# A change to a kernel

A Trainium2 kernel in raw Bass. Each change is traced through the code before it is run; then its result is given, and at the end why.

## The inputs

The reference program's inputs, by name, type and shape:

~~~text
x: float32 [6250, 256]
src: int32 [106250]
dst: int32 [106250]
L0_gnn_W1: float32 [256, 256]
L0_gnn_b1: float32 [256]
L0_gnn_W2: float32 [256, 256]
L0_gnn_b2: float32 [256]
L0_mix_Wq: float32 [256, 256]
L0_mix_Wkv: float32 [512, 256]
L0_mix_Wproj: float32 [256, 256]
L0_mix_bproj: float32 [256]
L0_ffn_router_w: float32 [32, 256]
L0_ffn_router_b: float32 [32]
L0_ffn_W1: float32 [32, 256, 64]
L0_ffn_b1: float32 [32, 64]
L0_ffn_W2: float32 [32, 64, 256]
L0_ffn_b2: float32 [32, 256]
~~~

## The kernel

This version passes the check below. Parts that the changes do not touch are left out, as marked.

~~~python
from contextlib import ExitStack
import concourse.bass as bass
from concourse import mybir
ALU = mybir.AluOpType
ACT = mybir.ActivationFunctionType
F32 = mybir.dt.float32
I32 = mybir.dt.int32
# ... lines 8 to 14 stand in the diff
G = NS // 2
PASS = 5
# ... lines 17 to 22 stand in the diff
    eng.wait_ge(sem, value)
def run(eng, n, stages, peel=4):
    lag = max(l for l, _ in stages)
    half = (n - peel) // 2
    def static(step):
        for l, work in stages:
            if 0 <= step - l < n:
                work(step - l, (step - l) % 2)
    for step in range(peel):
        static(step)
    with eng.Fori(0, half) as i:
        for u in range(2):
            for l, work in stages:
                work(i * 2 + (peel + u - l), (peel + u - l) % 2)
    for step in range(peel + 2 * half, n + lag):
        static(step)
def gps_layer(nc, x, src, dst, wkv, wyz, wq, wproj, bias3, rw, rb, w1, b1, w2, b2, out):
    y_table = nc.dram_tensor("y_table", [N, D], F32).ap()
    with ExitStack() as ctx:
        def sb(name, shape, dt=F32):
            return ctx.enter_context(nc.sbuf_tensor(name, shape, dt))
# ... lines 44 to 163 stand in the diff
            sp.dma_start(w2_sb, w2.rearrange("(j p) d -> p j d", p=128)).then_inc(s_f, 16)
            sp.dma_start(rw_sb[:], rw.rearrange("(c p) o -> p c o", p=128)).then_inc(s_f, 16)
            sp.dma_start(rb_sb[:], rb.rearrange("n -> () n").to_broadcast([128, NE])).then_inc(s_f, 16)
            sp.dma_start(b1_sb[:], b1).then_inc(s_f, 16)
            sp.dma_start(b2_sb[:], b2).then_inc(s_f, 16)
            for k in range(5):
                sp.wait_ge(f_y, 10 * (k + 1))
                for a, b in HALVES:
                    sp.dma_start(o_v[a:b, 10 * k:10 * k + 10], x_sb[a:b, 10 * k:10 * k + 10]).then_inc(f_out, 16)
# ... lines 173 to 197 stand in the diff
                gp.tensor_scalar(ve[:, par:par + 1], mv[:, par, 1:2], EPS, None, ALU.add).then_inc(p_ve, 1)
                gp.wait_ge(p_ve, s + 1)
                gp.tensor_tensor(rs[:, par:par + 1], ve[:, par:par + 1], mhalf[0:NB], ALU.pow).then_inc(v_rs, 1)
                gp.wait_ge(v_xn, s + 1)
# ... lines 202 to 248 stand in the diff
                act.copy(xt[:, par], ps[:, par, 0:250].rearrange("p (c n) -> p c n", c=2)).then_inc(a_xt, 1)
                act.copy(xnT[:, :, bass.ds(s * NB, NB)], ps[:, par, 0:250].rearrange("p (c n) -> p c n", c=2)).then_inc(a_xt2, 1)
            def kv_act(s, par):
                act.wait_ge(pe_kv, s + 1)
# ... lines 253 to 259 left out
                act.activation(kx[:, par], km[:, par], ACT.Exp).then_inc(a_kx, 1)
            run(act, NS, [(0, xt_copy), (1, kv_act)])
            def q_exp(g, par):
                act.wait_ge(v_qm, g + 1)
# ... lines 264 to 269 stand in the diff
                act.wait_ge(f_h, g * JH)
                act.wait_ge(f_lg, g * 2)
                act.copy(xfT[:].rearrange("p c t n -> p (c t n)"), ps[:, 0, 0:500]).then_inc(f_xt, 1)
                act.wait_ge(f_ot, g + 1)
                act.copy(oeT[:].rearrange("p t n -> p (t n)"), ps[0:NE, 1, 0:250]).then_inc(f_os, 1)
                act.wait_ge(f_o, g * 2)
                for j in range(JH):
                    act.wait_ge(f_h, g * JH + j + 1)
                    act.activation(hs[:, j, :], ps[:, 2 + j % 2, 0:250], ACT.Relu, bias=b1_sb[:, j:j + 1]).then_inc(f_hs, 1)
            with act.Fori(0, G) as g:
# ... lines 280 to 286 stand in the diff
                wait(pe, a_xt2, s - 1)
                for c in range(2):
                    mm = pe.transpose(ps[:, par, c * NB:(c + 1) * NB], xn[:, par, c * 128:(c + 1) * 128], ident[0:NB, 0:NB])
                mm.then_inc(pe_tr, 1)
            def kvyz(s, par):
# ... lines 292 to 299 left out
                for c in range(2):
                    mm = pe.matmul(ps[0:NB, 4 + par, :], xt[:, par, c, :], wyz_sb[:, c, :], start=(c == 0), stop=(c == 1))
                mm.then_inc(pe_yz, 1)
            def context(s, par):
                pe.wait_ge(v_kf, s + 1)
                pe.wait_ge(a_v, s + 1)
                for c in range(2):
                    mm = pe.matmul(ps[:, 6 + c, 0:129], kf[:, par, c * 128:(c + 1) * 128], vv[:, par, c * 129:(c + 1) * 129],
                                   start=False, stop=False, skip_group_check=True) if not (isinstance(s, int) and s in (0, NS - 1)) else \
                        pe.matmul(ps[:, 6 + c, 0:129], kf[:, par, c * 128:(c + 1) * 128], vv[:, par, c * 129:(c + 1) * 129],
# ... lines 310 to 316 stand in the diff
            pe.wait_ge(v_ct, 1)
            for c in range(2):
                mm = pe.matmul(ps[:, 1, c * 256:(c + 1) * 256], cbdT[:, c, :], wp_sb[:, c, :], start=True, stop=True)
            mm.then_inc(pe_m, 1)
# ... lines 321 to 337 left out
            def att(g, par):
                pe.wait_ge(v_qs, g + 1)
                wait(pe, v_at, g - 1)
                for t in range(2):
                    for o in range(2):
                        mm = pe.matmul(ps[0:NB, 6 + par, t * 256:(t + 1) * 256],
                                       qs[par][:, o * 250 + t * NB:o * 250 + (t + 1) * NB], msb[:, o, :],
                                       start=(o == 0), stop=(o == 1))
# ... lines 346 to 351 stand in the diff
                    pe.wait_ge(v_oh, it * UN + k + 1)
                    for c in range(PASS):
                        mm = pe.matmul(ps[0:NB, c, 0:D + 1], oneh[:, k % 2, c * NB:(c + 1) * NB], grow[:, k, :],
# ... lines 355 to 368 stand in the diff
                for c in range(2):
                    for t in range(2):
                        mm = pe.transpose(ps[:, 0, c * 250 + t * NB:c * 250 + (t + 1) * NB], fxf[:, t, c * 128:(c + 1) * 128],
                                          ident[0:NB, 0:NB])
                mm.then_inc(f_tr, 1)
                pe.wait_ge(f_xt, g + 1)
                for t in range(2):
                    for c in range(2):
                        mm = pe.matmul(ps[0:NB, 1, t * NE:(t + 1) * NE], xfT[:, c, t, :], rw_sb[:, c, :], start=(c == 0), stop=(c == 1))
# ... lines 378 to 392 left out
                for t in range(2):
                    for j in range(JH):
                        pe.matmul(ps[0:NB, 4 + t, 0:D], hs[:, j, t * NB:(t + 1) * NB], w2_sb[:, j, :], start=(j == 0), stop=False)
                    pe.matmul(ps[0:NB, 4 + t, 0:D], oeT[:, t, :], b2_sb[:], start=False, stop=True).then_inc(f_o, 1)
            with pe.Fori(0, G) as g:
# ... lines 398 to 405 stand in the diff
            v.tensor_tensor(bias[:], biast[:], bias_sb[:, 2], ALU.add).then_inc(v_bias, 1)
            v.wait_ge(s_in, 32)
            def norm(s, par):
                wait(v, v_rs, s - 1)
# ... lines 410 to 418 left out
            def kv_dve(s, par):
# ... lines 420 to 423 left out
                v.wait_ge(p_b, s + 1)
                v.tensor_tensor(x_sb[:, s, :], x_sb[:, s, :], ps[0:NB, 4 + par, 256:512], ALU.add).then_inc(v_base, 1)
                v.wait_ge(a_kx, s + 1)
                wait(v, pe_cx, s - 1)
# ... lines 428 to 440 stand in the diff
            v.tensor_copy(msb[:].rearrange("p c n -> p (c n)"), ps[:, 1, :]).then_inc(v_m, 1)
            def q_min(g, par):
                v.wait_ge(pe_q, g + 1)
                wait(v, a_qx, g - 1)
# ... lines 445 to 448 left out
            def q_scale(g, par):
# ... lines 450 to 454 left out
                wait(v, pe_at, g - 1)
                v.tensor_tensor(qs[par], qf[par], qm2[par], ALU.mult).then_inc(v_qs, 1)
            def base(g, par):
                v.wait_ge(pe_at, g + 1)
# ... lines 459 to 502 stand in the diff
                    v.bn_aggr(fmv[:, t], fst[:, t]).then_inc(f_ag, 1)
                    v.wait_ge(f_ag, s + 1)
                    v.wait_ge(f_rs, s + 1)
# ... lines 506 to 553 left out
~~~

## The check

Each version is built for the chip and then run in the instruction-level simulator with its race detector on. The run must end, and the outputs must be finite and agree with the reference within bounds. A version can fail by a data race, a semaphore race, a deadlock, NaN or inf, wrong values, a read of memory that it has not written, or a refusal by the build. The simulator fills memory that was never written with NaN and refuses most reads of bytes that still belong to an earlier tile.

## Change 1, to the kernel above

~~~diff
--- before.py
+++ after.py
@@ -8,7 +8,15 @@
 U32 = mybir.dt.uint32
 N, D = 6250, 256
 NB, NS = 125, 50
-E, EC = 106250, 832
+E = 106250
+GC = 15
+NG = 56
+GE = 128 * GC
+EC = NG * GC
+NI = NS // 2
+NW = NI * GC
+QP = NG // 2
+RING = 4
 HEADS, DH = 8, 32
 NE, H = 32, 64
 JH = NE * H // 128
@@ -17,6 +25,8 @@
 UN = 8
 EPS = 1e-5
 BIG = 1e30
+BF16 = mybir.dt.bfloat16
+F32R = mybir.dt.float32r
 def wait(eng, sem, value):
     if isinstance(value, int) and value <= 0:
         return
@@ -44,120 +54,170 @@
         def sem(name):
             return ctx.enter_context(nc.semaphore(name))
         ps = ctx.enter_context(nc.psum_tensor("ps", [128, 8, 512], F32))
-        arena = sb("arena", [128, 6000])
-        def part(at, p, *shape):
-            size = 1
-            for k in shape:
-                size *= k
-            names = [f"a{k}" for k in range(len(shape))]
-            flat = arena[0:p, at:at + size]
-            if len(shape) == 1:
-                return flat
-            return flat.rearrange(f"p ({' '.join(names)}) -> p {' '.join(names)}", **{m: k for m, k in zip(names, shape)})
         x_sb = sb("x_sb", [NB, NS, D])
-        agg_sb = sb("agg_sb", [NB, NS, D + 1])
-        xnT = sb("xnT", [128, 2, N])
-        wkv_sb = part(0, 128, 2, 2 * D)
-        wyz_sb = part(1024, 128, 2, 2 * D)
-        wq_sb = sb("wq_sb", [128, 2, D])
-        wp_sb = sb("wp_sb", [128, 2, D])
-        bias_sb = sb("bias_sb", [128, 3, D])
-        bias = sb("bias", [128, D])
-        biast = sb("biast", [128, D])
+        routed = sb("routed", [128, 2, NI, NG])
         ident = sb("ident", [128, 128])
-        st = sb("st", [NB, 2, 6])
-        mv = sb("mv", [NB, 2, 2])
-        rs = sb("rs", [NB, 2])
-        ve = sb("ve", [NB, 2])
         mhalf = sb("mhalf", [128, 1])
-        xn = part(2048, NB, 2, D)
-        xt = part(2560, 128, 2, 2, NB)
-        km = part(3060, NB, 2, D)
-        kx = part(3572, NB, 2, D)
-        kf = part(4084, NB, 2, D)
-        vv = part(4596, NB, 2, D + 2)
-        cx = sb("cx", [128, 2, 129])
-        cbd = sb("cbd", [128, 2, 128])
-        cbdT = sb("cbdT", [128, 2, 128])
-        hmask = sb("hmask", [128, 128])
-        hm0 = sb("hm0", [128, 128])
-        ksb = sb("ksb", [128, 2, 128])
-        msb = sb("msb", [128, 2, D])
-        src_i = sb("src_i", [128, EC], I32)
-        dst_i = sb("dst_i", [128, EC], I32)
-        srcf = src_i[:, :].bitcast(F32)
-        nodes = sb("nodes", [128, PASS, NB])
-        ixb = sb("ixb", [128, 2, UN // 2], U32)
-        grow = part(0, 128, UN, D + 1)
-        oneh = part(2056, 128, 2, PASS * NB)
+        iota_b = sb("iota_b", [128, 256], BF16)
+        window_ix = sb("window_ix", [128, NG], U32)
+        fits = sb("fits", [1, 1], I32)
+        phase = ExitStack()
+        def pb(name, shape, dt=F32):
+            return phase.enter_context(nc.sbuf_tensor(name, shape, dt))[:]
+        src_i = pb("src_i", [128, EC], I32)
+        dst_i = pb("dst_i", [128, EC], I32)
+        sf, df, tf = pb("sf", [128, EC]), pb("df", [128, EC]), pb("tf", [128, EC])
+        bi = pb("bi", [128, EC], I32)
+        bf, tile_f, blk, vs, vd = (pb(n, [128, EC]) for n in ("bf", "tile_f", "blk", "vs", "vd"))
+        valid = pb("valid", [128, EC])
+        base_f = pb("base_f", [128, NG])
+        pcol = pb("pcol", [128, 1])
+        win_f = pb("win_f", [128, NG])
+        iota_i = pb("iota_i", [128, NI])
+        iota_r = pb("iota_r", [128, 128], BF16)
+        restart = pb("restart", [128, NW], BF16)
+        before = pb("before", [128, 128], BF16)
+        ident_b = pb("ident_b", [128, 128], BF16)
+        ones_f = pb("ones_f", [128, 128])
+        ohI = [pb(f"ohI{k}", [128, NW], BF16) for k in range(2)]
+        pre = [pb(f"pre{k}", [128, NW], BF16) for k in range(2)]
+        prod = [pb(f"prod{k}", [128, NW]) for k in range(2)]
+        vals = [pb(f"vals{k}", [128, GC, 2, NI], BF16) for k in range(2)]
+        ohr = [pb(f"ohr{k}", [128, GC, 128], BF16) for k in range(2)]
+        rank = pb("rank", [128, EC])
+        top = pb("top", [128, 4])
+        good = pb("good", [128, 4])
+        phase.close()
+        agg_sb = pb("agg_sb", [NB, NS, D + 1])
+        xnT = pb("xnT", [128, 2, N])
+        wkv_sb = pb("wkv_sb", [128, 2, 2 * D])
+        wyz_sb = pb("wyz_sb", [128, 2, 2 * D])
+        wq_sb = pb("wq_sb", [128, 2, D])
+        wp_sb = pb("wp_sb", [128, 2, D])
+        bias_sb = pb("bias_sb", [128, 3, D])
+        bias = pb("bias", [128, D])
+        biast = pb("biast", [128, D])
+        st = pb("st", [NB, 2, 6])
+        mv = pb("mv", [NB, 2, 2])
+        rs = pb("rs", [NB, 2])
+        ve = pb("ve", [NB, 2])
+        xn = pb("xn", [NB, 2, D])
+        xt = pb("xt", [128, 2, 2, NB])
+        km = pb("km", [NB, 2, D])
+        kx = km
+        kf = pb("kf", [NB, 2, D])
+        vv = pb("vv", [NB, 2, D + 2])
+        cx = pb("cx", [128, 2, 129])
+        cbd = pb("cbd", [128, 2, 128])
+        cbdT = pb("cbdT", [128, 2, 128])
+        hmask = pb("hmask", [128, 128])
+        hm0 = pb("hm0", [128, 128])
+        ksb = pb("ksb", [128, 2, 128])
+        msb = pb("msb", [128, 2, D])
+        qm = [pb(f"qm{k}", [128, 500])[:] for k in range(2)]
+        qx = qm
+        dn = [pb(f"dn{k}", [128, 500])[:] for k in range(2)]
+        qm2 = dn
+        qf = [pb(f"qf{k}", [128, 500])[:] for k in range(2)]
+        qs = [wkv_sb[:, k, 0:500] for k in range(2)]
+        phase.close()
+        y_hi = pb("y_hi", [128, NG, D + 2], F32R)
+        y_lo = pb("y_lo", [128, NG, D], F32R)
+        raw = pb("raw", [128, 4, D])
+        wix = pb("wix", [128, 2, 4], U32)
+        cnt_T = [pb(f"cnt_T{k}", [128, 2, 2, 128], F32R) for k in range(2)]
+        oht = pb("oht", [128, RING, 2, 128], BF16)
+        ohs = pb("ohs", [128, RING, 2, 256], BF16)
+        cm = pb("cm", [NB, 2])
+        cr = pb("cr", [NB, 2])
+        phase.close()
+        agg2 = pb("agg2", [NB, NS, D + 1])
+        src2 = pb("src2", [128, EC], I32)
+        dst2 = pb("dst2", [128, EC], I32)
+        srcf = pb("srcf", [128, EC])
+        nodes = pb("nodes", [128, PASS, NB])
+        ixb = pb("ixb", [128, 2, UN // 2], U32)
+        grow = pb("grow", [128, UN, D + 1])
+        oneh = pb("oneh", [128, 2, PASS * NB])
+        rc = pb("rc", [NB, NS])
+        rc0 = pb("rc0", [NB, NS])
+        phase.close()
+        w1_sb = pb("w1_sb", [128, 2, NE * H])
+        w2_sb = pb("w2_sb", [128, JH, D])
+        hs = pb("hs", [128, JH, 250])
+        off0 = pb("off0", [NE, NE * H])
+        rw_sb = pb("rw_sb", [128, 2, NE])
+        rb_sb = pb("rb_sb", [128, NE])
+        b1_sb = pb("b1_sb", [128, JH])
+        b2_sb = pb("b2_sb", [NE, D])
+        iota_e = pb("iota_e", [128, NE])
+        xfT = pb("xfT", [128, 2, 2, NB])
+        lg = pb("lg", [NB, 2, NE])
+        mx = pb("mx", [NB, 2, 8])
+        mi = pb("mi", [NB, 2, 8], U32)
+        mf = pb("mf", [NB, 2, 1])
+        oe = pb("oe", [NB, 2, NE])
+        oeT = pb("oeT", [NE, 2, NB])
+        fst = pb("fst", [NB, 2, 6])
+        fmv = pb("fmv", [NB, 2, 2])
+        frs = pb("frs", [NB, 2])
+        fve = pb("fve", [NB, 2])
+        fxf = pb("fxf", [NB, 2, D])
+        phase.close()
         s_in, s_w, s_id, s_c = sem("s_in"), sem("s_w"), sem("s_id"), sem("s_c")
         v_bias, v_st, v_ag, v_rs, v_xn = sem("v_bias"), sem("v_st"), sem("v_ag"), sem("v_rs"), sem("v_xn")
         p_b, pe_tr, a_xt, a_xt2, pe_kv, pe_yz = sem("p_b"), sem("pe_tr"), sem("a_xt"), sem("a_xt2"), sem("pe_kv"), sem("pe_yz")
         v_km, a_kx, v_kf, a_v, a_y, v_base, pe_cx = (sem(n) for n in ("v_km", "a_kx", "v_kf", "a_v", "a_y", "v_base", "pe_cx"))
-        y_out, v_cx, v_cm, pe_ct, v_ct, pe_m, v_m = (sem(n) for n in ("y_out", "v_cx", "v_cm", "pe_ct", "v_ct", "pe_m", "v_m"))
+        y_out, v_cx, v_bd, pe_ct, v_ct, pe_m, v_m = (sem(n) for n in ("y_out", "v_cx", "v_bd", "pe_ct", "v_ct", "pe_m", "v_m"))
         pe_q, v_qm, a_qx, v_qf, pe_dn, v_dn, v_rc, v_qs, pe_at, v_at = (sem(n) for n in (
             "pe_q", "v_qm", "a_qx", "v_qf", "pe_dn", "v_dn", "v_rc", "v_qs", "pe_at", "v_at"))
         s_e, v_e, p_ix, p_z, v_sub, v_oh, pe_e, pe_pass, v_agg = (sem(n) for n in (
             "s_e", "v_e", "p_ix", "p_z", "v_sub", "v_oh", "pe_e", "pe_pass", "v_agg"))
         g_in = [sem(f"g_in{k}") for k in range(UN)]
-        s_f, p_ve = sem("s_f"), sem("p_ve")
+        s_f, p_ve, p_k = sem("s_f"), sem("p_ve"), sem("p_k")
         f_c, f_rc, f_x1, f_st, f_ag, f_rs, f_xf = (sem(n) for n in ("f_c", "f_rc", "f_x1", "f_st", "f_ag", "f_rs", "f_xf"))
         f_tr, f_xt, f_lg, f_lb, f_mx, f_ix, f_if, f_oh, f_ot, f_os, f_h, f_hs, f_o, f_r, f_y = (sem(n) for n in (
             "f_tr", "f_xt", "f_lg", "f_lb", "f_mx", "f_ix", "f_if", "f_oh", "f_ot", "f_os", "f_h", "f_hs", "f_o", "f_r", "f_y"))
         f_out = sem("f_out")
         alone_v, alone_gp = sem("alone_v"), sem("alone_gp")
-        xnT_flat = xnT[:, :, :].rearrange("p a b -> p (a b)")
-        w1_sb = xnT_flat[:, 0:2 * NE * H].rearrange("p (c j) -> p c j", c=2)
-        w2_sb = xnT_flat[:, 4096:4096 + JH * D].rearrange("p (j d) -> p j d", j=JH)
-        hs = xnT_flat[:, 8192:8192 + JH * 250].rearrange("p (j n) -> p j n", j=JH)
-        rw_sb = sb("rw_sb", [128, 2, NE])
-        rb_sb = sb("rb_sb", [128, NE])
-        b1_sb = sb("b1_sb", [128, JH])
-        b2_sb = sb("b2_sb", [NE, D])
-        off0 = part(3306, NE, NE * H)
-        iota_e = sb("iota_e", [128, NE])
-        rc = sb("rc", [NB, NS])
-        rc0 = sb("rc0", [NB, NS])
-        xfT = sb("xfT", [128, 2, 2, NB])
-        lg = sb("lg", [NB, 2, NE])
-        mx = sb("mx", [NB, 2, 8])
-        mi = sb("mi", [NB, 2, 8], U32)
-        mf = sb("mf", [NB, 2, 1])
-        oe = sb("oe", [NB, 2, NE])
-        oeT = sb("oeT", [NE, 2, NB])
-        fst = sb("fst", [NB, 2, 6])
-        fmv = sb("fmv", [NB, 2, 2])
-        frs = sb("frs", [NB, 2])
-        fxf = sb("fxf", [NB, 2, D])
-        qm = [part(0 + 500 * k, 128, 500) for k in range(2)]
-        qx = [part(1000 + 500 * k, 128, 500) for k in range(2)]
-        qf = [part(2000 + 500 * k, 128, 500) for k in range(2)]
-        dn = [part(3000 + 500 * k, 128, 500) for k in range(2)]
-        qs = [part(4000 + 500 * k, 128, 500) for k in range(2)]
-        qm2 = [part(5000 + 500 * k, 128, 500) for k in range(2)]
+        r_ld, r_pad, r_v, pe_base, r_fit, pe_fit = (sem(n) for n in ("r_ld", "r_pad", "r_v", "pe_base", "r_fit", "pe_fit"))
+        r_oh, r_pre, pe_rk, r_prod, r_r, r_ohr, p_val, pe_rt, a_rv, r_ready = (sem(n) for n in (
+            "r_oh", "r_pre", "pe_rk", "r_prod", "r_r", "r_ohr", "p_val", "pe_rt", "a_rv", "r_ready"))
+        w_ix, a_hi, v_lo, v_o, pe_a, a_cn, pe_d, v_cm, v_cr, v_ev, x1_ready = (sem(n) for n in (
+            "w_ix", "a_hi", "v_lo", "v_o", "pe_a", "a_cn", "pe_d", "w_cm", "w_cr", "v_ev", "x1_ready"))
+        p_one, b_rc, b_x1, q_c = sem("p_one"), sem("b_rc"), sem("b_x1"), sem("q_c")
+        w_in = [sem(f"w_in{k}") for k in range(4)]
         x_v = x.rearrange("(b s) d -> b s d", s=NS)
         y_v = y_table.rearrange("(b s) d -> b s d", s=NS)
         o_v = out.rearrange("(b s) d -> b s d", s=NS)
         HALVES = ((0, 112), (112, NB))
         block = ctx.enter_context(nc.Block())
+        def load_edges(eng, t_src, t_dst, done):
+            last = E - (NG - 1) * GE
+            rows = last // GC
+            for t, w in ((t_src, src), (t_dst, dst)):
+                eng.dma_start(t[:, 0:(NG - 1) * GC].rearrange("p (g c) -> p g c", c=GC),
+                              w[0:(NG - 1) * GE].rearrange("(g p c) -> p g c", p=128, c=GC)).then_inc(done, 16)
+                eng.dma_start(t[0:rows, (NG - 1) * GC:EC],
+                              w[(NG - 1) * GE:(NG - 1) * GE + rows * GC].rearrange("(p c) -> p c", c=GC)).then_inc(done, 16)
+                eng.dma_start(t[rows:rows + 1, (NG - 1) * GC:(NG - 1) * GC + last - rows * GC],
+                              w[(NG - 1) * GE + rows * GC:E].rearrange("(p c) -> p c", p=1)).then_inc(done, 16)
         @block.sync
         def _(sp):
+            sp.wait_ge(r_pad, 2)
+            load_edges(sp, src_i, dst_i, r_ld)
             for a, b in HALVES:
                 sp.dma_start(x_sb[a:b], x_v[a:b]).then_inc(s_in, 16)
+            sp.wait_ge(r_fit, 1)
+            sp.wait_ge(a_rv, NG)
             for k, (t, w) in enumerate(((wkv_sb, wkv), (wyz_sb, wyz), (wq_sb, wq), (wp_sb, wproj))):
                 sp.dma_start(t[:], w.rearrange("(c p) o -> p c o", p=128)).then_inc(s_w, 16)
             sp.dma_start(bias_sb[:], bias3.rearrange("a d -> () a d").to_broadcast([128, 3, D])).then_inc(s_w, 16)
-            full = E // EC
-            sp.wait_ge(v_e, 2)
-            for t, w in ((src_i, src), (dst_i, dst)):
-                sp.dma_start(t[0:full], w[0:full * EC].rearrange("(p c) -> p c", c=EC)).then_inc(s_e, 16)
-                sp.dma_start(t[full:full + 1, 0:E - full * EC],
-                             w[full * EC:E].rearrange("(p c) -> p c", p=1)).then_inc(s_e, 16)
             for k in range(5):
                 sp.wait_ge(a_y, 10 * (k + 1))
                 for a, b in HALVES:
                     sp.dma_start(y_v[a:b, 10 * k:10 * k + 10], agg_sb[a:b, 10 * k:10 * k + 10, 0:D]).then_inc(y_out, 16)
-            sp.wait_ge(pe_q, G)
+            sp.wait_ge(x1_ready, 1)
             for c in range(2):
                 sp.dma_start(w1_sb[:, c].rearrange("p (e h) -> p e h", e=NE),
                              w1[:, c * 128:(c + 1) * 128].rearrange("e p h -> p e h")).then_inc(s_f, 16)
@@ -173,25 +233,44 @@
             sp.wait_ge(f_out, 160)
         @block.gpsimd
         def _(gp):
-            gp.memset(ident[:], 0.0).then_inc(s_id, 1)
+            gp.memset(src_i[:], -1).then_inc(r_pad, 1)
+            gp.memset(dst_i[:], 0).then_inc(r_pad, 1)
+            gp.memset(ident[:], 0.0).then_inc(q_c, 1)
+            gp.memset(ident_b[:], 0.0).then_inc(q_c, 1)
+            gp.memset(before[:], 1.0).then_inc(q_c, 1)
+            gp.memset(ones_f[:], 1.0).then_inc(q_c, 1)
+            gp.memset(restart[:], 1.0).then_inc(q_c, 1)
+            gp.memset(mhalf[:], -0.5).then_inc(q_c, 1)
+            gp.wait_ge(q_c, 6)
+            for m in (ident, ident_b):
+                gp.affine_select(out=m[:], in_=m[:], compare_op=ALU.not_equal, fill=1.0, base=0,
+                                 pattern=[[-1, 128]], channel_multiplier=1).then_inc(q_c, 1)
+            gp.affine_select(out=before[:], in_=before[:], compare_op=ALU.is_gt, fill=0.0, base=0,
+                             pattern=[[1, 128]], channel_multiplier=-1).then_inc(q_c, 1)
+            gp.memset(restart[:].rearrange("p (i c) -> p i c", c=GC)[:, :, 0:1], 0.0).then_inc(q_c, 1)
+            for t, pattern, base, mult in ((iota_b, [[1, 256]], 1, 0), (iota_r, [[1, 128]], 0, 0),
+                                           (iota_i, [[1, NI]], 0, 0), (pcol, [[1, 1]], 0, 1)):
+                gp.iota(t[:], pattern, base=base, channel_multiplier=mult, allow_small_or_imprecise_dtypes=True).then_inc(q_c, 1)
+            def values(g, par):
+                gp.wait_ge(r_oh, g + 1)
+                wait(gp, pe_rt, g - 1)
+                hot = ohI[par][:].rearrange("p (i c) -> p c i", c=GC)
+                for k, t in enumerate((vd, vs)):
+                    col = t[:, bass.ds(g * GC, GC)].rearrange("p (c a) -> p c a", a=1).to_broadcast([128, GC, NI])
+                    gp.tensor_tensor(vals[par][:, :, k, :], hot, col, ALU.mult).then_inc(p_val, 1)
+            run(gp, NG, [(0, values)])
+            gp.wait_ge(r_fit, 1)
+            gp.wait_ge(a_rv, NG)
             gp.memset(hm0[:], 1.0).then_inc(s_id, 1)
+            gp.memset(vv[:], 1.0).then_inc(s_id, 1)
             gp.wait_ge(s_id, 2)
-            gp.affine_select(out=ident[:], in_=ident[:], compare_op=ALU.not_equal, fill=1.0, base=0,
-                             pattern=[[-1, 128]], channel_multiplier=1).then_inc(s_id, 1)
             gp.affine_select(out=hm0[:].rearrange("p (a b) -> p a b", b=DH), in_=hm0[:].rearrange("p (a b) -> p a b", b=DH),
                              compare_op=ALU.is_ge, fill=0.0, base=0,
                              pattern=[[-DH, 128 // DH], [0, DH]], channel_multiplier=1).then_inc(s_id, 1)
-            gp.wait_ge(s_id, 4)
+            gp.wait_ge(s_id, 3)
             gp.affine_select(out=hmask[:].rearrange("p (a b) -> p a b", b=DH), in_=hm0[:].rearrange("p (a b) -> p a b", b=DH),
                              compare_op=ALU.is_ge, fill=0.0, base=DH - 1,
                              pattern=[[DH, 128 // DH], [0, DH]], channel_multiplier=-1).then_inc(s_id, 1)
-            gp.iota(nodes[:], [[1, PASS], [NS, NB]], base=0, channel_multiplier=0,
-                    allow_small_or_imprecise_dtypes=True).then_inc(s_id, 1)
-            gp.iota(iota_e[:], [[1, NE]], base=0, channel_multiplier=0,
-                    allow_small_or_imprecise_dtypes=True).then_inc(s_id, 1)
-            gp.memset(vv[:], 1.0).then_inc(s_id, 1)
-            gp.memset(mhalf[:], -0.5).then_inc(s_id, 1)
-            gp.wait_ge(s_id, 9)
             def add_bias(s, par):
                 gp.wait_ge(v_ag, s + 1)
                 gp.sem_inc(alone_gp, 1)
@@ -202,47 +281,73 @@
                 gp.tensor_tensor(x_sb[:, s, :], x_sb[:, s, :], bias[0:NB], ALU.add).then_inc(p_b, 1)
             gp.wait_ge(v_bias, 2)
             run(gp, NS, [(0, add_bias)])
-            gp.wait_ge(s_e, 64)
             gp.wait_ge(y_out, 160)
             gp.wait_ge(v_at, G)
-            gp.memset(grow[:], 1.0).then_inc(s_c, 1)
-            gp.memset(off0[:], 0.0).then_inc(s_c, 1)
-            gp.wait_ge(s_c, 2)
+            fast = gp.value_load(fits[0:1, 0:1], min_val=0, max_val=1)
+            with gp.If(fast == 1):
+                gp.memset(y_hi[:, :, D:D + 2].bitcast(F32), 1.0).then_inc(p_one, 1)
+                with gp.Fori(0, NG // 4) as j:
+                    gp.tensor_copy(wix[:, 0, :], window_ix[:, bass.ds(j * 4, 4)]).then_inc(w_ix, 1)
+                    gp.wait_ge(w_ix, j + 1)
+                    for k in range(4):
+                        gp.wait_ge(v_lo, j * 4)
+                        gp.sem_inc(alone_gp, 1)
+                        gp.indirect_dma_start(raw[:, k, :], None, y_table,
+                                              bass.IndirectOffsetOnAxis(ap=wix[:, 0, k:k + 1], axis=0)).then_inc(w_in[k], 16)
+            with gp.If(fast == 0):
+                gp.memset(src2[:], -1).then_inc(s_c, 1)
+                gp.memset(dst2[:], 0).then_inc(s_c, 1)
+                gp.memset(grow[:], 1.0).then_inc(s_c, 1)
+                gp.iota(nodes[:], [[1, PASS], [NS, NB]], base=0, channel_multiplier=0,
+                        allow_small_or_imprecise_dtypes=True).then_inc(s_c, 1)
+                gp.wait_ge(s_c, 4)
+                load_edges(gp, src2, dst2, s_e)
+                gp.wait_ge(s_e, 96)
+                def gather(it, j, first):
+                    for hf in range(2):
+                        if not first:
+                            for k in range(UN // 2):
+                                gp.wait_ge(g_in[hf * UN // 2 + k], it * 16)
+                        gp.tensor_copy(ixb[:, hf, :], dst2[:, bass.ds(j * UN + hf * (UN // 2), UN // 2)]).then_inc(p_ix, 1)
+                        gp.wait_ge(p_ix, it * 2 + hf + 1)
+                        for k in range(UN // 2):
+                            kk = hf * (UN // 2) + k
+                            if not first:
+                                gp.wait_ge(pe_e, it * UN - (UN - kk - 1))
+                            gp.sem_inc(alone_gp, 1)
+                            gp.indirect_dma_start(grow[:, kk, 0:D], None, y_table,
+                                                  bass.IndirectOffsetOnAxis(ap=ixb[:, hf, k:k + 1], axis=0)
+                                                  ).then_inc(g_in[kk], 16)
+                STEPS = EC // UN
+                gather(0, 0, True)
+                with gp.Fori(1, STEPS) as j:
+                    gather(j, j, False)
+                with gp.Fori(1, NS // PASS) as r:
+                    with gp.Fori(0, STEPS) as j:
+                        gather(r * STEPS + j, j, False)
+            gp.wait_ge(x1_ready, 1)
+            gp.memset(off0[:], 0.0).then_inc(p_k, 1)
+            gp.iota(iota_e[:], [[1, NE]], base=0, channel_multiplier=0, allow_small_or_imprecise_dtypes=True).then_inc(p_k, 1)
+            gp.wait_ge(p_k, 2)
             gp.affine_select(out=off0[:].rearrange("p (a b) -> p a b", b=H), in_=off0[:].rearrange("p (a b) -> p a b", b=H),
                              compare_op=ALU.is_equal, fill=-BIG, base=0,
-                             pattern=[[-1, NE], [0, H]], channel_multiplier=1).then_inc(s_c, 1)
-            def gather(it, j, first):
-                for hf in range(2):
-                    if not first:
-                        for k in range(UN // 2):
-                            gp.wait_ge(g_in[hf * UN // 2 + k], it * 16)
-                    gp.tensor_copy(ixb[:, hf, :], dst_i[:, bass.ds(j * UN + hf * (UN // 2), UN // 2)]).then_inc(p_ix, 1)
-                    gp.wait_ge(p_ix, it * 2 + hf + 1)
-                    for k in range(UN // 2):
-                        kk = hf * (UN // 2) + k
-                        if not first:
-                            gp.wait_ge(pe_e, it * UN - (UN - kk - 1))
-                        gp.sem_inc(alone_gp, 1)
-                        gp.indirect_dma_start(grow[:, kk, 0:D], None, y_table,
-                                              bass.IndirectOffsetOnAxis(ap=ixb[:, hf, k:k + 1], axis=0)
-                                              ).then_inc(g_in[kk], 16)
-            STEPS = EC // UN
-            gather(0, 0, True)
-            with gp.Fori(1, STEPS) as j:
-                gather(j, j, False)
-            with gp.Fori(1, NS // PASS) as r:
-                with gp.Fori(0, STEPS) as j:
-                    gather(r * STEPS + j, j, False)
+                             pattern=[[-1, NE], [0, H]], channel_multiplier=1).then_inc(p_k, 1)
             with gp.Fori(0, G) as g:
                 for t in range(2):
                     gp.wait_ge(f_ag, g * 2 + t + 1)
                     gp.sem_inc(alone_gp, 1)
-                    gp.tensor_scalar(ve[:, t:t + 1], fmv[:, t, 1:2], EPS, None, ALU.add).then_inc(p_ve, 1)
+                    gp.tensor_scalar(fve[:, t:t + 1], fmv[:, t, 1:2], EPS, None, ALU.add).then_inc(p_ve, 1)
                     gp.wait_ge(p_ve, g * 2 + t + 1 + NS)
-                    gp.tensor_tensor(frs[:, t:t + 1], ve[:, t:t + 1], mhalf[0:NB], ALU.pow).then_inc(f_rs, 1)
+                    gp.tensor_tensor(frs[:, t:t + 1], fve[:, t:t + 1], mhalf[0:NB], ALU.pow).then_inc(f_rs, 1)
         @block.scalar
         def _(act):
-            act.wait_ge(s_id, 8)
+            def store_slots(g, par):
+                act.wait_ge(pe_rt, g + 1)
+                act.copy(routed[:, :, :, bass.ds(g, 1)].rearrange("p k i a -> p k (i a)"),
+                         ps[:, 2 + par, 0:2 * NI].rearrange("p (k i) -> p k i", k=2)).then_inc(a_rv, 1)
+            run(act, NG, [(0, store_slots)])
+            act.wait_ge(r_fit, 1)
+            act.wait_ge(s_id, 4)
             def xt_copy(s, par):
                 act.wait_ge(pe_tr, s + 1)
                 wait(act, pe_yz, s - 1)
@@ -264,6 +369,27 @@
                 wait(act, v_qf, g - 1)
                 act.activation(qx[par], qm[par], ACT.Exp).then_inc(a_qx, 1)
             run(act, G, [(0, q_exp)])
+            def high(q):
+                for t in range(2):
+                    k = (2 * q + t) % 4 if isinstance(q, int) else t
+                    act.wait_ge(w_in[k], 16 * ((2 * q + t) // 4 + 1))
+                    act.copy(y_hi[:, 2 * q + t, 0:D], raw[:, k, :]).then_inc(a_hi, 1)
+            def counts(n, par):
+                act.wait_ge(pe_a, n + 1)
+                wait(act, pe_d, n - 1)
+                act.copy(cnt_T[par][:].rearrange("p t h n -> p (t h n)"), ps[:, par, :]).then_inc(a_cn, 1)
+            act.wait_ge(v_at, G)
+            fast = act.value_load(fits[0:1, 0:1], min_val=0, max_val=1)
+            with act.If(fast == 1):
+                for q in range(QP):
+                    high(q)
+                    if q >= 2:
+                        counts(q - 2, q % 2)
+                for q in range(QP - 2, QP):
+                    counts(q, q % 2)
+                with act.Fori(QP // 4, NI * QP // 4) as m:
+                    for u in range(4):
+                        counts(m * 4 + u, u % 2)
             act.wait_ge(s_f, 112)
             def xf_copy(g, par):
                 act.wait_ge(f_tr, g + 1)
@@ -280,7 +406,30 @@
                 xf_copy(g, 0)
         @block.tensor
         def _(pe):
-            pe.wait_ge(s_id, 8)
+            pe.wait_ge(q_c, 14)
+            pe.wait_ge(r_v, 1)
+            pe.matmul(ps[:, 4, 0:NG], ones_f[0:1, :], df[0:1, :].rearrange("p (g c) -> p g c", c=GC)[:, :, 0:1].rearrange("p g a -> p (g a)"),
+                      start=True, stop=True).then_inc(pe_base, 1)
+            def ranks(g, par):
+                pe.wait_ge(r_pre, g + 1)
+                wait(pe, r_prod, g - 1)
+                total = pre[par][:].rearrange("p (i c) -> p i c", c=GC)[:, :, GC - 1:GC].to_broadcast([128, NI, GC])
+                pe.matmul(ps[:, par, 0:NW], before[:], total, start=True, stop=False)
+                pe.matmul(ps[:, par, 0:NW], ident_b[:], pre[par][:], start=False, stop=True).then_inc(pe_rk, 1)
+            def route(g, par):
+                pe.wait_ge(r_ohr, g + 1)
+                pe.wait_ge(p_val, g * 2 + 2)
+                wait(pe, a_rv, g - 1)
+                for c in range(GC):
+                    mm = pe.matmul(ps[:, 2 + par, 0:2 * NI], ohr[par][:, c, :], vals[par][:, c].rearrange("p k i -> p (k i)"),
+                                   start=(c == 0), stop=(c == GC - 1))
+                mm.then_inc(pe_rt, 1)
+            run(pe, NG, [(0, ranks), (1, route)])
+            pe.wait_ge(r_ready, 1)
+            pe.matmul(ps[0:1, 5, 0:1], good[:, 3:4], ones_f[:, 0:1], start=True, stop=True).then_inc(pe_fit, 1)
+            pe.wait_ge(r_fit, 1)
+            pe.wait_ge(a_rv, NG)
+            pe.wait_ge(s_id, 4)
             pe.wait_ge(s_w, 80)
             def tr(s, par):
                 pe.wait_ge(v_xn, s + 1)
@@ -310,7 +459,7 @@
                                   start=(s == 0), stop=(s == NS - 1), skip_group_check=True)
                 mm.then_inc(pe_cx, 1)
             run(pe, NS, [(0, tr), (1, kvyz), (2, context)])
-            pe.wait_ge(v_cm, 4)
+            pe.wait_ge(v_bd, 4)
             for c in range(2):
                 mm = pe.transpose(ps[:, 0, c * 128:(c + 1) * 128], cbd[:, c, :], ident[:])
             mm.then_inc(pe_ct, 1)
@@ -346,6 +495,47 @@
                 mm.then_inc(pe_at, 1)
             run(pe, G, [(0, q), (1, den), (2, att)])
             pe.wait_ge(v_at, G)
+            def count(n, buf, par):
+                pe.wait_ge(v_o, n + 1)
+                wait(pe, a_cn, n - 1)
+                for t in range(2):
+                    mm = pe.matmul(ps[:, par, t * 256:(t + 1) * 256], oht[:, buf, t, :], ohs[:, buf, t, :], start=True, stop=True)
+                mm.then_inc(pe_a, 1)
+            def add_up(n, q, par, first, last):
+                pe.wait_ge(a_cn, n + 1)
+                for t in range(2):
+                    g = q * 2 + t
+                    for h in range(2):
+                        w = cnt_T[par][:, t, h, 0:NB + 1]
+                        pe.matmul(ps[0:NB + 1, 2 + h, 0:D + 2], w, y_hi[:, g, :], start=(first and t == 0), stop=False)
+                        mm = pe.matmul(ps[0:NB + 1, 2 + h, 0:D], w, y_lo[:, g, :], start=False, stop=(last and t == 1))
+                mm.then_inc(pe_d, 1)
+            def block_sums(i, n0, windows):
+                def ready(q):
+                    if windows:
+                        pe.wait_ge(v_lo, q * 2 + 2)
+                        if q == 0:
+                            pe.wait_ge(p_one, 1)
+                for q in range(4):
+                    count(n0 + q, q, q % 2)
+                    if q:
+                        if q == 1 and not windows:
+                            pe.wait_ge(v_ev, i)
+                        ready(q - 1)
+                        add_up(n0 + (q - 1), q - 1, (q - 1) % 2, q == 1, False)
+                with pe.Fori(1, QP // 4) as m:
+                    for u in range(4):
+                        count(n0 + m * 4 + u, u, u % 2)
+                        if windows:
+                            pe.wait_ge(v_lo, m * 8 + u * 2)
+                        add_up(n0 + m * 4 + (u - 1), m * 4 + (u - 1), (u - 1) % 2, False, False)
+                ready(QP - 1)
+                add_up(n0 + (QP - 1), QP - 1, (QP - 1) % 2, False, True)
+            fast = pe.value_load(fits[0:1, 0:1], min_val=0, max_val=1)
+            with pe.If(fast == 1):
+                block_sums(0, 0, True)
+                with pe.Fori(1, NI) as i:
+                    block_sums(i, i * QP, False)
             def edges(it, first, last):
                 for k in range(UN):
                     pe.wait_ge(g_in[k], it * 16 + 16)
@@ -355,14 +545,16 @@
                                        start=(first and k == 0), stop=(last and k == UN - 1), skip_group_check=True)
                     mm.then_inc(pe_e, 1)
             STEPS = EC // UN
-            with pe.Fori(0, NS // PASS) as r:
-                pe.wait_ge(v_agg, r)
-                edges(r * STEPS, True, False)
-                with pe.Fori(1, STEPS - 1) as j:
-                    edges(r * STEPS + j, False, False)
-                edges(r * STEPS + (STEPS - 1), False, True)
-            pe.wait_ge(v_agg, NS // PASS)
-            pe.wait_ge(s_c, 3)
+            with pe.If(fast == 0):
+                pe.wait_ge(s_c, 4)
+                with pe.Fori(0, NS // PASS) as r:
+                    pe.wait_ge(v_agg, r)
+                    edges(r * STEPS, True, False)
+                    with pe.Fori(1, STEPS - 1) as j:
+                        edges(r * STEPS + j, False, False)
+                    edges(r * STEPS + (STEPS - 1), False, True)
+            pe.wait_ge(x1_ready, 1)
+            pe.wait_ge(p_k, 3)
             pe.wait_ge(s_f, 112)
             def ffn(g):
                 pe.wait_ge(f_xf, g * 2 + 2)
@@ -398,8 +590,70 @@
                 ffn(g)
         @block.vector
         def _(v):
-            v.memset(src_i[:], -1).then_inc(v_e, 1)
-            v.memset(dst_i[:], 0).then_inc(v_e, 1)
+            steps = [0]
+            def then(ins):
+                steps[0] += 1
+                ins.then_inc(r_v, 1)
+                v.wait_ge(r_v, steps[0])
+            v.wait_ge(r_ld, 96)
+            then(v.tensor_copy(df[:], dst_i[:]))
+            then(v.tensor_copy(sf[:], src_i[:]))
+            then(v.tensor_scalar(tf[:], sf[:], -(NS - 1) / 2, 1.0 / NS, ALU.add, ALU.mult))
+            then(v.tensor_copy(bi[:], tf[:]))
+            then(v.tensor_copy(bf[:], bi[:]))
+            then(v.scalar_tensor_tensor(tile_f[:], bf[:], -float(NS), sf[:], ALU.mult, ALU.add))
+            then(v.tensor_scalar(tf[:], tile_f[:], 0.5, -0.25, ALU.mult, ALU.add))
+            then(v.tensor_copy(bi[:], tf[:]))
+            then(v.tensor_copy(blk[:], bi[:]))
+            then(v.scalar_tensor_tensor(tf[:], blk[:], -2.0, tile_f[:], ALU.mult, ALU.add))
+            then(v.scalar_tensor_tensor(tf[:], tf[:], 128.0, bf[:], ALU.mult, ALU.add))
+            then(v.tensor_scalar(vs[:], tf[:], 1.0, None, ALU.add))
+            then(v.tensor_scalar(valid[:], sf[:], 0.0, None, ALU.is_ge))
+            then(v.tensor_scalar(tf[:], valid[:], -1000.0, 1000.0, ALU.mult, ALU.add))
+            then(v.tensor_tensor(blk[:], blk[:], tf[:], ALU.add))
+            v.wait_ge(pe_base, 1)
+            then(v.tensor_copy(base_f[:], ps[:, 4, 0:NG]))
+            then(v.tensor_tensor(tf[:].rearrange("p (g c) -> p g c", c=GC), df[:].rearrange("p (g c) -> p g c", c=GC),
+                                 base_f[:].rearrange("p (g a) -> p g a", a=1).to_broadcast([128, NG, GC]), ALU.subtract))
+            then(v.tensor_scalar(vd[:], tf[:], 1.0, None, ALU.add))
+            then(v.tensor_tensor(tf[:], tf[:], valid[:], ALU.mult))
+            then(v.tensor_reduce(top[:, 0:1], tf[:], mybir.AxisListType.X, ALU.max))
+            then(v.tensor_reduce(top[:, 1:2], tf[:], mybir.AxisListType.X, ALU.min))
+            then(v.tensor_scalar(win_f[:], base_f[:], pcol[:, 0:1], float(N - 1), ALU.add, ALU.min))
+            then(v.tensor_copy(window_ix[:], win_f[:]))
+            v.wait_ge(q_c, 14)
+            def hot_block(g, par):
+                wait(v, p_val, 2 * (g - 1))
+                col = blk[:, bass.ds(g * GC, GC)].rearrange("p (a c) -> p a c", a=1).to_broadcast([128, NI, GC])
+                v.tensor_tensor(ohI[par][:].rearrange("p (i c) -> p i c", c=GC), col,
+                                iota_i[:].rearrange("p (i a) -> p i a", a=1).to_broadcast([128, NI, GC]), ALU.is_equal).then_inc(r_oh, 1)
+                v.wait_ge(r_oh, g + 1)
+                wait(v, pe_rk, g - 1)
+                v.sem_inc(alone_v, 1)
+                v.tensor_tensor_scan(pre[par][:], restart[:], ohI[par][:], 0.0, ALU.mult, ALU.add).then_inc(r_pre, 1)
+            def hot_rank(g, par):
+                v.wait_ge(pe_rk, g + 1)
+                v.scalar_tensor_tensor(prod[par][:], ps[:, par, 0:NW], -1.0, ohI[par][:], ALU.add, ALU.mult).then_inc(r_prod, 1)
+                v.wait_ge(r_prod, g + 1)
+                wait(v, pe_rt, g - 1)
+                v.tensor_reduce(rank[:, bass.ds(g * GC, GC)], prod[par][:].rearrange("p (i c) -> p c i", c=GC),
+                                mybir.AxisListType.X, ALU.add).then_inc(r_r, 1)
+                v.wait_ge(r_r, g + 1)
+                for c in range(GC):
+                    last = v.tensor_scalar(ohr[par][:, c, :], iota_r[:], rank[:, bass.ds(g * GC + c, 1)], None, ALU.is_equal)
+                last.then_inc(r_ohr, 1)
+            run(v, NG, [(0, hot_block), (1, hot_rank)])
+            v.wait_ge(r_r, NG)
+            then(v.tensor_reduce(top[:, 2:3], rank[:], mybir.AxisListType.X, ALU.max))
+            then(v.tensor_scalar(good[:, 0:1], top[:, 0:1], 127.0, None, ALU.is_le))
+            then(v.tensor_scalar(good[:, 1:2], top[:, 1:2], 0.0, None, ALU.is_ge))
+            then(v.tensor_scalar(good[:, 2:3], top[:, 2:3], 127.0, None, ALU.is_le))
+            then(v.tensor_tensor(good[:, 0:1], good[:, 0:1], good[:, 1:2], ALU.mult))
+            v.tensor_tensor(good[:, 3:4], good[:, 0:1], good[:, 2:3], ALU.mult).then_inc(r_ready, 1)
+            v.wait_ge(pe_fit, 1)
+            v.tensor_scalar(fits[:], ps[0:1, 5, 0:1], 128.0, None, ALU.is_equal).then_inc(r_fit, 1)
+            v.wait_ge(r_fit, 1)
+            v.wait_ge(a_rv, NG)
             v.wait_ge(s_w, 80)
             v.tensor_tensor(biast[:], bias_sb[:, 0], bias_sb[:, 1], ALU.add).then_inc(v_bias, 1)
             v.wait_ge(v_bias, 1)
@@ -428,13 +682,13 @@
                 v.scalar_tensor_tensor(kf[:, par], ps[0:NB, 2 + par, 0:256], 0.0, kx[:, par], ALU.max, ALU.add).then_inc(v_kf, 1)
             run(v, NS, [(0, norm), (1, kv_dve)])
             v.wait_ge(pe_cx, NS)
-            v.wait_ge(s_id, 8)
+            v.wait_ge(s_id, 4)
             for c in range(2):
                 v.tensor_copy(cx[:, c], ps[:, 6 + c, 0:129]).then_inc(v_cx, 1)
             v.wait_ge(v_cx, 2)
             for c in range(2):
-                v.tensor_tensor(cbd[:, c], cx[:, c, 0:128], hmask[:], ALU.mult).then_inc(v_cm, 1)
-                v.tensor_scalar(ksb[:, c], hmask[:], cx[:, c, 128:129], None, ALU.mult).then_inc(v_cm, 1)
+                v.tensor_tensor(cbd[:, c], cx[:, c, 0:128], hmask[:], ALU.mult).then_inc(v_bd, 1)
+                v.tensor_scalar(ksb[:, c], hmask[:], cx[:, c, 128:129], None, ALU.mult).then_inc(v_bd, 1)
             v.wait_ge(pe_ct, 1)
             v.tensor_copy(cbdT[:].rearrange("p c n -> p (c n)"), ps[:, 0, 0:256]).then_inc(v_ct, 1)
             v.wait_ge(pe_m, 1)
@@ -459,44 +713,80 @@
                 v.tensor_tensor(x_sb[:, bass.ds(g * 2, 2), :], x_sb[:, bass.ds(g * 2, 2), :],
                                 ps[0:NB, 6 + par, :].rearrange("p (t d) -> p t d", t=2), ALU.add).then_inc(v_at, 1)
             run(v, G, [(0, q_min), (1, q_scale), (2, base)])
-            v.wait_ge(s_e, 64)
-            v.tensor_copy(srcf[:], src_i[:]).then_inc(v_sub, 1)
             v.wait_ge(v_at, G)
-            v.wait_ge(v_sub, 1)
-            v.wait_ge(y_out, 160)
-            STEPS = EC // UN
-            def hot(it, j, first):
-                for k in range(UN):
-                    if not (first and k < 2):
+            def low(q):
+                for t in range(2):
+                    v.wait_ge(a_hi, 2 * q + t + 1)
+                    v.tensor_tensor(y_lo[:, 2 * q + t, :], raw[:, (2 * q + t) % 4, :], y_hi[:, 2 * q + t, 0:D].bitcast(F32),
+                                    ALU.subtract).then_inc(v_lo, 1)
+            def hot_slots(n, q, buf, i):
+                wait(v, pe_a, n - (RING - 1))
+                for t in range(2):
+                    c = i * NG + q * 2 + t
+                    v.tensor_scalar(oht[:, buf, t, :], iota_b[:, 0:128], routed[:, 0].rearrange("p i g -> p (i g)")[:, bass.ds(c, 1)],
+                                    None, ALU.is_equal)
+                    last = v.tensor_scalar(ohs[:, buf, t, :], iota_b[:], routed[:, 1].rearrange("p i g -> p (i g)")[:, bass.ds(c, 1)],
+                                           None, ALU.is_equal)
+                last.then_inc(v_o, 1)
+            def means(i):
+                v.wait_ge(pe_d, i * QP + QP)
+                v.tensor_scalar(cm[:], ps[0:NB, 2:4, D], 1.0, None, ALU.max).then_inc(v_cm, 1)
+                v.wait_ge(v_cm, i + 1)
+                v.reciprocal(cr[:], cm[:]).then_inc(v_cr, 1)
+                v.wait_ge(v_cr, i + 1)
+                for h in range(2):
+                    last = v.scalar_tensor_tensor(x_sb[:, i * 2 + h, :], ps[0:NB, 2 + h, 0:D], cr[:, h:h + 1], x_sb[:, i * 2 + h, :],
+                                                  ALU.mult, ALU.add)
+                last.then_inc(v_ev, 1)
+            fast = v.value_load(fits[0:1, 0:1], min_val=0, max_val=1)
+            with v.If(fast == 1):
+                for q in range(QP):
+                    hot_slots(q, q, q % RING, 0)
+                    low(q)
+                with v.Fori(1, NI) as i:
+                    for q in range(RING):
+                        hot_slots(i * QP + q, q, q, i)
+                    means(i - 1)
+                    with v.Fori(1, QP // RING) as m:
+                        for u in range(RING):
+                            hot_slots(i * QP + m * RING + u, m * RING + u, u, i)
+                means(NI - 1)
+                v.wait_ge(v_ev, NI)
+            with v.If(fast == 0):
+                v.wait_ge(s_c, 4)
+                v.wait_ge(s_e, 96)
+                v.tensor_copy(srcf[:], src2[:]).then_inc(v_sub, 1)
+                STEPS = EC // UN
+                def hot(it, j):
+                    for k in range(UN):
                         v.wait_ge(pe_e, it * UN + k - 1)
-                    v.tensor_scalar(oneh[:, k % 2], nodes[:].rearrange("p a b -> p (a b)"),
-                                    srcf[:, bass.ds(j * UN + k, 1)], None, ALU.is_equal).then_inc(v_oh, 1)
-            with v.Fori(0, NS // PASS) as r:
-                v.wait_ge(v_sub, r + 1)
-                for k in range(2):
-                    v.wait_ge(pe_e, r * STEPS * UN)
-                    v.tensor_scalar(oneh[:, k], nodes[:].rearrange("p a b -> p (a b)"), srcf[:, k:k + 1], None, ALU.is_equal).then_inc(v_oh, 1)
-                for k in range(2, UN):
-                    v.wait_ge(pe_e, r * STEPS * UN + (k - 1))
-                    v.tensor_scalar(oneh[:, k % 2], nodes[:].rearrange("p a b -> p (a b)"), srcf[:, k:k + 1], None, ALU.is_equal).then_inc(v_oh, 1)
-                with v.Fori(1, STEPS) as j:
-                    hot(r * STEPS + j, j, False)
-                v.wait_ge(pe_e, r * STEPS * UN + STEPS * UN)
-                v.tensor_copy(agg_sb[:, bass.ds(r * PASS, PASS), :], ps[0:NB, 0:PASS, 0:D + 1]).then_inc(v_agg, 1)
-                v.wait_ge(v_oh, r * STEPS * UN + STEPS * UN)
-                v.tensor_scalar(srcf[:], srcf[:], -float(PASS), None, ALU.add).then_inc(v_sub, 1)
-            v.wait_ge(v_agg, NS // PASS)
-            v.tensor_scalar(rc0[:], agg_sb[:, :, D], 1.0, None, ALU.max).then_inc(f_rc, 1)
-            v.wait_ge(f_rc, 1)
-            v.reciprocal(rc[:], rc0[:]).then_inc(f_rc, 1)
-            v.wait_ge(f_rc, 2)
+                        v.tensor_scalar(oneh[:, k % 2], nodes[:].rearrange("p a b -> p (a b)"),
+                                        srcf[:, bass.ds(j * UN + k, 1)], None, ALU.is_equal).then_inc(v_oh, 1)
+                with v.Fori(0, NS // PASS) as r:
+                    v.wait_ge(v_sub, r + 1)
+                    for k in range(UN):
+                        v.wait_ge(pe_e, r * STEPS * UN + (k - 1 if k >= 2 else 0))
+                        v.tensor_scalar(oneh[:, k % 2], nodes[:].rearrange("p a b -> p (a b)"), srcf[:, k:k + 1], None, ALU.is_equal).then_inc(v_oh, 1)
+                    with v.Fori(1, STEPS) as j:
+                        hot(r * STEPS + j, j)
+                    v.wait_ge(pe_e, r * STEPS * UN + STEPS * UN)
+                    v.tensor_copy(agg2[:, bass.ds(r * PASS, PASS), :], ps[0:NB, 0:PASS, 0:D + 1]).then_inc(v_agg, 1)
+                    v.wait_ge(v_oh, r * STEPS * UN + STEPS * UN)
+                    v.tensor_scalar(srcf[:], srcf[:], -float(PASS), None, ALU.add).then_inc(v_sub, 1)
+                v.wait_ge(v_agg, NS // PASS)
+                v.tensor_scalar(rc0[:], agg2[:, :, D], 1.0, None, ALU.max).then_inc(b_rc, 1)
+                v.wait_ge(b_rc, 1)
+                v.reciprocal(rc[:], rc0[:]).then_inc(b_rc, 1)
+                v.wait_ge(b_rc, 2)
+                with v.Fori(0, NS) as t:
+                    v.scalar_tensor_tensor(x_sb[:, t, :], agg2[:, t, 0:D], rc[:, bass.ds(t, 1)], x_sb[:, t, :], ALU.mult, ALU.add).then_inc(b_x1, 1)
+                v.wait_ge(b_x1, NS)
+            v.sem_inc(x1_ready, 1)
             v.wait_ge(s_f, 112)
+            v.wait_ge(p_k, 3)
             with v.Fori(0, G) as g:
                 for t in range(2):
                     s = g * 2 + t
-                    v.scalar_tensor_tensor(x_sb[:, s, :], agg_sb[:, s, 0:D], rc[:, bass.ds(s, 1)], x_sb[:, s, :], ALU.mult, ALU.add).then_inc(f_x1, 1)
-                    v.wait_ge(f_x1, s + 1)
-                    v.sem_inc(alone_v, 1)
                     v.bn_stats(fst[:, t], x_sb[:, s, :]).then_inc(f_st, 1)
                     v.wait_ge(f_st, s + 1)
                     v.sem_inc(alone_v, 1)
~~~

### Trace

1. The diff, in order.
 - Constants: EC=840 (56 groups of 15), NI=25, NW=375, QP=28, RING=4.
 - Buffers: the arena goes. `x_sb`, `routed`, `ident`, `mhalf`, `iota_b`, `window_ix` and `fits` persist, and five phases share the bytes after them. `kx = km`, `qx = qm` and `qm2 = dn` become aliases, and `qs` lies in `wkv_sb`.
 - sync: `load_edges` in six DMAs (`r_ld`); weights wait for `r_fit` and `a_rv`; FFN weights wait for `x1_ready`.
 - gpsimd: constants (`q_c`), `values`, an If with a window gather (`wix`, `raw`, `w_in`), an If with the old gather, then `off0` and `iota_e`.
 - scalar: `store_slots` from banks 2 and 3, `high`, `counts`.
 - tensor: base in bank 4, ranks in banks 0 and 1, routes in 2 and 3, fit in 5, then counts in 0 and 1, sums in 2 and 3.
 - vector: decoding, `hot_block`, `hot_rank`, `fits`, `low`, `hot_slots`, `means`, and the fallback.

2. Does phase 2 fit? Persistent: 51200+11200+512+4+512+224+4 = 63656. Phase 2: `agg_sb` 51400, `xnT` 50000, weights 8192+4096, biases 3072+2048, statistics 80, `xn` 2048, `xt` 2000, `km` 2048, `kf` 2048, `vv` 2064, `cx` 1032, `cbd`, `cbdT` and `ksb` 3072, masks 1024, `msb` 2048, q buffers 12000. That is 148272, and 211928 in all. The Trainium skill's SBUF page gives about 208 KiB usable, 212992 bytes. About 1 KiB remains, and rounding the odd sizes up to 32 bytes costs some 330. Phase 3 is near 129.5 KB and the rest are smaller. It fits.

3. Edge loading: last = 106250-55*1920 = 650, rows = 43, remainder 5. Both memsets raise `r_pad` to 2 before any DMA. Six DMAs give 96, matching `v.wait_ge(r_ld, 96)`.
   `q_c`: 6 memsets, 3 selects, 1 memset, 4 iotas = 14, as awaited. `s_id`: 2+1+1 = 4, as awaited.

4. Decoding: node 49 gives (49-24.5)/50 = 0.49, so block 0; node 50 gives 0.51, so block 1. Tile 1 gives 0.25, so pair 0. `vs` reaches 1+128+124 = 253 and an accepted `vd` reaches 128; both are exact in bf16. Padding gets `blk` near -1000, so its one-hot is zero, its rank is 0 and its values are zero: it adds nothing.

5. Ranks, g=0: `hot_block(0)` writes `ohI[0]` and `pre[0]`; tensor writes bank 0; `hot_rank(0)` reads it. At g=2, `ranks` waits `r_prod`>=1, which frees bank 0. `ohI[0]` is rewritten after `p_val`>=2, so gpsimd has read it; `pre[0]` after `pe_rk`>=1; `ohr[0]` and `vals[0]` after `pe_rt`>=1. The loop makes steps 4 to 55, and step 56 finishes `hot_rank(55)`. The pattern holds through g=55. Whether the builder accepts the [25,15] moving view against a flat 375-column output and the bf16 scan output is not settled by anything printed; the Trainium skill does not say.

6. Can phase 2 overwrite phase 1 early? Each engine waits `r_fit`>=1 and `a_rv`>=56. `a_rv` follows `pe_rt`, which follows `p_val` and `r_ohr`; `r_fit` follows the fit matmul's read of `good`. Closed.

7. Phase 3: vector writes `oht` and `ohs` before any `y_out` wait. They sit at offsets about 123360 to 129504, over `km`, `kf`, `vv` and nearby, not over `agg_sb` at 0 to 51400, which the DMAs read. `v.wait_ge(v_at, G)` follows every tensor read of those. Gpsimd waits `y_out`>=160 before touching `y_hi`, and scalar's `high` follows the gathers. No overlap remains open here.

8. The window gather. Copy: `gp.tensor_copy(wix[:, 0, :], window_ix[:, bass.ds(j * 4, 4)])`, then `gp.wait_ge(w_ix, j + 1)`, then four indirect DMAs, each behind `gp.wait_ge(v_lo, j * 4)`, with offsets from `wix[:, 0, k:k + 1]`.
   - j=0: the copy gives `w_ix`=1; `v_lo`>=0 passes; four DMAs are issued, each finishing later on `w_in[k]`=16.
   - j=1: the copy comes first and writes the same sixteen bytes per partition. What precedes it? Only the issue of four DMAs. `v_lo`>=4 is awaited after the copy. That wait would imply the gathers completed, through `a_hi` and `w_in`, but it stands too late.
   - Middle trip j=7: the copy runs after `v_lo`>=24 at best, which proves trip 5's gathers complete, not trip 6's four. The last trip, j=13, is the same against trip 12.
   Does the second slot help? `wix` is [128, 2, 4], but the literal index is 0 on every trip. The fallback waits `g_in` for every gather of a half before rewriting that half of `ixb`; no `w_in` wait exists on gpsimd. Can queue order close it? The Trainium skill's DMA page says the ordering an author has is the completion semaphore, and its GPSIMD page says consecutive Pool instructions are no barrier between cores. So the offset read of one trip and the overwrite of the next are unordered.

9. Is this branch reached? Groups of 1920 edges at mean degree 17 span about 113 nodes, below 128 if the edges are sorted by dst, and a pair-block gets about 77 per group. `fits` is then 1. The printed lines do not show the sorting, but the design aims at it.

10. Remaining fast path. `count(n)` waits `a_cn`>=n-1 and `counts(n)` waits `pe_d`>=n-1, so banks 0 and 1 and `cnt_T` are freed in pairs. `hot_slots` at n=28i+3 waits `pe_a`>=28i, already supplied. `raw[k]` is refilled after `v_lo`>=4j, which is right. Tensor waits `v_ev`>=i before block i opens banks 2 and 3; `means(i-1)` waits `pe_d`>=28i, and the four `hot_slots` ahead of it let `count` start. Scalar covers 28 counts and then 28 to 699. No cycle appears.

11. Ending: `x1_ready` follows `v_ev`>=25 or `b_x1`>=50, so phase 5 starts after its predecessors. `p_k` reaches 3 and `s_f` 112 as before. The aliases meet left-out lines in `kv_act` and `q_scale`; those are not judged.

12. Weighing: arithmetic, counts and phase handovers close. The one open access is the rewrite of `wix[:, 0, :]` while the previous trip's gathers may still read it, unordered on every trip after the first. It ranks above the unknown builder rules on the scan and moving operand. The forecast is a data race on `wix`, with a pass only if the simulator treats the offset read as finished at issue.

Verdict before the run: it fails with a data race (chance of passing: 21 in 100).

### Result

The version failed with a data race.

~~~text
RaceCondition: Single-core race (core 0)
WRITE(wix) without proper synchronization with prior op READ(wix) that updates w_in0 to 16, but this WRITE only waited on w_in0 >= 0.
Prior Instruction I-296 :  PL DMACopy out=[dt.float32@raw_set:[[1024, 128], [1, 256]]] in=[dt.float32@y_table_set:[[256, 6250], [1, 256]], dt.uint32@wix_set:[[8, 128], [1, 1]], R[Pool_last_index_294]] queue=qPoolDynamic mode=Copy oob_is_err=True cce_op=AluOpType.bypass single_packet=False ant_dge_precooked=False  update:S[w_in0]+=16
Current Instruction I-282 :  PL TensorCopy out=[dt.uint32@wix_set:[[8, 128], [1, 4]]] in=[dt.uint32@window_ix_set:R[Pool_tmp_287][[56, 128], [1, 4]]]  update:S[w_ix]++1
~~~

## Trying a fix

Step 8 found this fault. The WRITE, I-282, is the copy into `wix[:, 0, :]`; the prior READ, I-296, is the gather that raises `w_in0` to 16. The copy "only waited on w_in0 >= 0". Needed: each `w_in[k]` at 16 per finished trip before the copy.

~~~diff
--- before.py
+++ after.py
@@ -288,4 +288,6 @@
                 gp.memset(y_hi[:, :, D:D + 2].bitcast(F32), 1.0).then_inc(p_one, 1)
                 with gp.Fori(0, NG // 4) as j:
+                    for k in range(4):
+                        gp.wait_ge(w_in[k], j * 16)
                     gp.tensor_copy(wix[:, 0, :], window_ix[:, bass.ds(j * 4, 4)]).then_inc(w_ix, 1)
                     gp.wait_ge(w_ix, j + 1)
~~~

At trip j each `w_in[k]` has had exactly j gathers, so 16*j means all of them have finished reading `wix`. Trip 0 waits for 0. The last trip waits for 208. No cycle arises: those gathers are already issued and depend on nothing later. No count or space changes. The remaining risk is a fault that the first one hid in the fast path or the FFN phase, which the failed run had not reached; the traced handovers there close. Chance of passing: 76 in 100.

The patched version passed the check.

The run confirms that the four `w_in[k]` waits order the copy behind the earlier gathers in the simulator; the patched version was not run on a chip. It cures the fault. Only the copy's overlap with those gathers is given up, because `gp.wait_ge(v_lo, j * 4)` already held back the next DMAs. No other printed place needs the same mend: the fallback's `gather` already waits on `g_in`.

## Why change 1 failed

The rule that decides the case is in the Trainium skill's DMA page: the ordering that an author has for a DMA is its completion semaphore. The simulator's message applies it to the read of the offsets. Before the change no `wix` existed, and `gather` guarded `ixb` with its `g_in` waits before each copy after its first call.

Harm on a chip is unclear. The Trainium skill's GPSIMD page lets a core start its share of the next instruction early, which does not by itself tell when an indirect DMA reads its offsets.

The trace in hindsight. The forecast was right, and step 8 decided it.

Step 4 is false in "Padding gets `blk` near -1000". `valid` is 0 there, so the added term is 0 * -1000 + 1000 = +1000, and `blk` is 24 + 1000 = 1024. The one-hot is still zero.

Step 6 is false in "Each engine waits `r_fit`>=1 and `a_rv`>=56". The scalar engine, which raises `a_rv` itself, waits only for `r_fit` and then for `s_id`>=4. The handover still closes, because gpsimd raises `s_id` only after its own `a_rv` wait.

The message's DMA stands in the fast branch, so step 9's doubt whether it is reached is settled for the check's data. The pass of the patched version settles for the build the doubts of step 5 on the [25,15] view and the bf16 scan, and whether the buffers of step 2 fit. Step 11 left the aliases unjudged because they meet left-out lines; that pass closes them for the simulator only.

To carry over. When a loop refills an offset tile that indirect DMAs read, check that a wait that proves those DMAs complete stands before the refill, since a wait placed after it protects only the destination.
